# A change to a kernel

A Trainium2 kernel in Tile. Each change is traced through the code before it is run; then its result is given, and at the end why.

## The inputs

From the reference program:

~~~python
kernel_name = 'mk_conv_preact_d2_conv_nchw256_c8e142'
def setup_inputs(seed: int = 0):
    np.random.seed(seed)
    _w = jnp.asarray
    def _rec_inputs():
        import jax
        import jax.numpy as jnp
        _gk = jax.random.key(seed)
        x = -0.0003482 + 1 * jax.random.normal(jax.random.fold_in(_gk, 1), (8, 256, 96, 96), jnp.float32)
        return x
    x = _rec_inputs()
    def _L0_conv_setup():
        import jax, jax.numpy as jnp
        import numpy as np
        NUM_HEADS = 8
        EPS = 1e-12
        def pconv(x, w, b=None):
            y = jnp.einsum('bchw,oc->bohw', x, w)
            if b is not None:
                y = y + b[None, :, None, None]
            return y
        def l2_normalize_lastdim(z):
            n = jnp.sqrt(jnp.sum(jnp.real(z * jnp.conj(z)), axis=-1, keepdims=True))
            return z / jnp.maximum(n, EPS)
        key = jax.random.key(seed)
        ks = jax.random.split(key, 9)
        b, c, h, w = (8, 256, 96, 96)
        scale = 0.02
        x = jax.random.normal(ks[0], (b, c, h, w), dtype=jnp.float32)
        w1 = jax.random.normal(ks[1], (c, c), dtype=jnp.float32) * scale
        b1 = jax.random.normal(ks[2], (c,), dtype=jnp.float32) * scale
        w2 = jax.random.normal(ks[3], (c, c), dtype=jnp.float32) * scale
        b2 = jax.random.normal(ks[4], (c,), dtype=jnp.float32) * scale
        w3 = jax.random.normal(ks[5], (c, c), dtype=jnp.float32) * scale
        b3 = jax.random.normal(ks[6], (c,), dtype=jnp.float32) * scale
        w_out = jax.random.normal(ks[7], (c, c), dtype=jnp.float32) * scale
        temperature = jnp.ones((NUM_HEADS, 1, 1), dtype=jnp.float32)
        return {'x': x, 'w1': w1, 'b1': b1, 'w2': w2, 'b2': b2, 'w3': w3, 'b3': b3, 'w_out': w_out, 'temperature': temperature}
    _L0_conv_all = _L0_conv_setup()
    _L0_conv_in = {k: v for k, v in _L0_conv_all.items() if k in ('w1', 'b1', 'w2', 'b2', 'w3', 'b3', 'w_out', 'temperature', )}
    del _L0_conv_all
    def _L1_conv_setup():
        import jax, jax.numpy as jnp
        import numpy as np
        EPS = 1e-06
        key = jax.random.key(seed)
        ks = jax.random.split(key, 7)
        B, C, H, W = (8, 256, 128, 128)
        ratio = 8
        d = C // ratio
        x = jax.random.normal(ks[0], (B, C, H, W), dtype=jnp.float32)
        Wq = jax.random.normal(ks[1], (d, C), dtype=jnp.float32) * 0.05
        bq = jax.random.normal(ks[2], (d,), dtype=jnp.float32) * 0.05
        Wk = jax.random.normal(ks[3], (d, C), dtype=jnp.float32) * 0.05
        bk = jax.random.normal(ks[4], (d,), dtype=jnp.float32) * 0.05
        Wv = jax.random.normal(ks[5], (C, C), dtype=jnp.float32) * 0.05
        bv = jax.random.normal(ks[6], (C,), dtype=jnp.float32) * 0.05
        return {'x': x, 'Wq': Wq, 'bq': bq, 'Wk': Wk, 'bk': bk, 'Wv': Wv, 'bv': bv}
    _L1_conv_all = _L1_conv_setup()
    _L1_conv_in = {k: v for k, v in _L1_conv_all.items() if k in ('Wq', 'bq', 'Wk', 'bk', 'Wv', 'bv', )}
    del _L1_conv_all
    return {
        "x": x,
        "L0_conv_w1": _L0_conv_in["w1"],
        "L0_conv_b1": _L0_conv_in["b1"],
        "L0_conv_w2": _L0_conv_in["w2"],
        "L0_conv_b2": _L0_conv_in["b2"],
        "L0_conv_w3": _L0_conv_in["w3"],
        "L0_conv_b3": _L0_conv_in["b3"],
        "L0_conv_w_out": _L0_conv_in["w_out"],
        "L0_conv_temperature": _L0_conv_in["temperature"],
        "L1_conv_Wq": _L1_conv_in["Wq"],
        "L1_conv_bq": _L1_conv_in["bq"],
        "L1_conv_Wk": _L1_conv_in["Wk"],
        "L1_conv_bk": _L1_conv_in["bk"],
        "L1_conv_Wv": _L1_conv_in["Wv"],
        "L1_conv_bv": _L1_conv_in["bv"],
    }
~~~

## The kernel

This version passes the check below. Parts that the changes do not touch are left out, as marked.

~~~python
from contextlib import ExitStack
from math import pi, sin
import concourse.bass as bass
import concourse.tile as tile
from concourse import mybir
from concourse.masks import make_identity
from concourse._compat import with_exitstack
F32 = mybir.dt.float32
AF = mybir.ActivationFunctionType
ALU = mybir.AluOpType
AX = mybir.AxisListType
P = 128
KC = 2
HEAD = 32
D = 32
ROWS = 8
TR = 6
T0 = 4
NZ = 33
NH = 8
GN_EPS = 1e-5
NORM_EPS = 1e-12
KSUM_EPS = 1e-6
@with_exitstack
def two_layer_kernel(ctx: ExitStack, tc: tile.TileContext, x, w1t, b1, w2t, b2, w3, b3, wot, temp,
                     wqt, bq, wkt, bk, wvt, bv, gavg, gmat, tmat, out):
    nc = tc.nc
    B, C, H, W = x.shape
    HW = H * W
    NT = H // ROWS
    TW = ROWS * W
    CH = 384
    PR = CH // W
    NC = HW // CH
    NB = 4
    NS = NC // NB
    assert C == KC * P and H == W and TW == 2 * CH and NT == 2 * NS and NC == 2 * NT and W <= P and H % TR == 0
    const = ctx.enter_context(tc.tile_pool(name="const", bufs=1))
    one = ctx.enter_context(tc.tile_pool(name="one", bufs=1))
    two = ctx.enter_context(tc.tile_pool(name="two", bufs=2))
    three = ctx.enter_context(tc.tile_pool(name="three", bufs=3))
    ring = ctx.enter_context(tc.tile_pool(name="ring", bufs=4))
    psum = ctx.enter_context(tc.tile_pool(name="psum", bufs=5, space=bass.MemoryType.PSUM))
    dram = ctx.enter_context(tc.tile_pool(name="dram", bufs=1, space=bass.MemoryType.DRAM))
    pacc = ctx.enter_context(tc.tile_pool(name="pacc", bufs=3, space=bass.MemoryType.PSUM))
    x_v = x.rearrange("b (k p) h w -> b p k (h w)", p=P)
    out_v = out.rearrange("b (k p) h w -> b p k (h w)", p=P)
    arenas = [const.tile([P, KC, HW], F32, name=f"arena{i}") for i in range(2)]
    def x_of(b):
        return arenas[b % 2]
    def y_of(b):
        return arenas[1 - b % 2]
    def x_col(h):
        if h < H // 2:
            t, r = divmod(h, PR)
        elif h == H // 2:
            t, r = 0, 2 * PR - 1
        else:
            t = (H - h) // PR
            r = 2 * PR - 1 - (H - h) % PR
        return ((NT - 1 - t) * ROWS + r) * W
    def chunk_rows(c):
        t, half = NT - 1 - c // 2, c % 2
        if not half:
            return [(PR * t, PR)]
        return [(H - PR * t - PR + 1, PR)] if t else [(H - PR + 1, PR - 1), (H // 2, 1)]
    def acc_tile(name):
        return pacc.tile([P, 512], F32, tag="acc", name=name)
    def ring_tile(name):
        return ring.tile([P, 6 * C], F32, tag="ring", name=name)
    def ps_tile(name):
        return psum.tile([P, 512], F32, tag="ps", name=name)
    loaded = set()
    def load_x(b, t):
        loaded.add((b, t))
        if (b, t) == (0, NT - 1):
            for h in (H // 2 - PR, H // 2 + PR - 1, H // 2 - 2, H // 2 + 1):
                nc.sync.dma_start(out=x_of(b)[:, :, x_col(h):x_col(h) + 2 * W], in_=x_v[b, :, :, h * W:(h + 2) * W])
            return
        for c in (2 * (NT - 1 - t), 2 * (NT - 1 - t) + 1):
            for h, n in chunk_rows(c):
                nc.sync.dma_start(out=x_of(b)[:, :, x_col(h):x_col(h) + n * W], in_=x_v[b, :, :, h * W:(h + n) * W])
# ... lines 83 to 87 left out
    ident = const.tile([P, P], F32, name="ident")
    make_identity(nc, ident)
    ones = const.tile([P, P], F32, name="ones")
    nc.vector.memset(ones, 1.0)
    mask4 = const.tile([P, D + 4], F32, name="mask4")
    nc.vector.memset(mask4, 0.0)
    gsel = const.tile([P, NZ, 4], F32, name="gsel")
    nc.vector.memset(gsel, 0.0)
    esel = const.tile([P, 4], F32, name="esel")
# ... lines 97 to 102 left out
    rep4 = const.tile([P, P], F32, name="rep4")
    sel8 = const.tile([P, 8 * D], F32, name="sel8")
    NX = 6
    xT = const.tile([P, NX, 2, C + 2], F32, name="xT")
    turn = [0]
    def sum_slot():
        turn[0] += 1
        return xT[:, NX - 2 + turn[0] % 2]
    at = const.tile([P, KC, NZ + 3, NH], F32, name="at")
    nc.vector.memset(at, 0.0)
    gavg_sb = const.tile([P, P], F32, name="gavg_sb")
# ... lines 114 to 116 left out
    pw = const.tile([P, 4], F32, name="pw")
# ... lines 118 to 128 left out
    hw2 = const.tile([P, 1], F32, name="hw2")
# ... lines 130 to 132 left out
    epsb = const.tile([P, 1], F32, name="epsb")
    nc.vector.memset(epsb, GN_EPS)
    wo = const.tile([P, KC, C], F32, name="wo")
    wo_v = wot.rearrange("(n q) o -> q n o", q=HEAD)
    wkq0 = const.tile([P, KC, 2, D], F32, name="wkq0")
    for c, v in enumerate((wkt, wqt)):
        nc.scalar.dma_start(out=wkq0[:, :, c, :], in_=v.rearrange("(k p) o -> p k o", p=P))
    b12 = const.tile([P, 2, P], F32, name="b12")
    b3col = const.tile([P, KC], F32, name="b3col")
    bkq4 = const.tile([P, 2], F32, name="bkq4")
    tcol = const.tile([P, KC], F32, name="tcol")
# ... lines 144 to 160 left out
    csn = const.tile([P, 3, H], F32, name="csn")
    N = H // 2
# ... lines 163 to 168 left out
    rt = dram.tile([H, 2 * W], F32, name="rt")
    rb = dram.tile([H, 2 * W], F32, name="rb")
    rx = dram.tile([H // TR, W, TR, W + 1], F32, name="rx")
    xtd = dram.tile([2, (H // 2 - PR * T0 + 1) * W, C], F32, name="xtd")
    def tables():
# ... lines 174 to 196 left out
        load_small()
    def window(h, n, back):
        v = (rb if back else rt)[h:h + n, 0 if back else 1:]
        return bass.AP(v.tensor, v.offset, [[1, W], [2 * W, n], [1, W]])
    def turned(c, h, w):
        return xtd[c, (h - PR * T0) * W + w:]
    def stats_chunk(st, b, c):
        for k in range(KC):
            nc.vector.bn_stats(out=st[:, k, c, :], in_=x_of(b)[:, k, c * CH:(c + 1) * CH])
    def new_stats(name):
        return two.tile([P, KC, NC, 6], F32, tag="st", name=name)
    def channels(st, name):
        mv = two.tile([P, KC, 2], F32, tag="mv", name=f"mv_{name}")
        for k in range(KC):
            nc.vector.bn_aggr(out=mv[:, k, :], in_=st[:, k, :, :].rearrange("p n s -> p (n s)"))
        return mv
    def group_norm(mv, name):
        yield 2
        pm = ps_tile(f"gm_{name}")
# ... lines 216 to 218 left out
        dm = two.tile([P, KC], F32, tag="dm", name=f"dm_{name}")
        nc.vector.tensor_sub(dm, mv[:, :, 0], pm[:, 0:KC])
        dv = two.tile([P, KC], F32, tag="dv", name=f"dv_{name}")
        nc.scalar.activation(dv, dm, AF.Square)
        nmean = two.tile([P, KC], F32, tag="nmean", name=f"nmean_{name}")
# ... lines 224 to 226 left out
        sd = two.tile([P, KC], F32, tag="sd", name=f"sd_{name}")
        nc.scalar.activation(sd, pv[:, 0:KC], AF.Sqrt, bias=epsb)
        rstd = two.tile([P, KC], F32, tag="rstd", name=f"rstd_{name}")
        nc.vector.reciprocal(rstd, sd)
        return nmean, rstd, dm
    def image(t):
        return t.rearrange("p k (h w) -> p k h w", w=W)
    s0 = {}
    evicted = {}
    def pair_sums(b):
        st0 = new_stats(f"st0_{b}")
        acc = [acc_tile(f"acc{c}_{b}") for c in range(2)]
        def products(t, np_, first, last):
            for c in range(2):
                for m in range(KC):
                    mm = nc.tensor.matmul(acc[c][:, m * C:m * C + (KC - m) * P], lhsT=t[0:np_, c, m * P:(m + 1) * P],
                                          rhs=t[0:np_, c, m * P:C], start=(first and m == 0), stop=(last and c == 1),
                                          skip_group_check=True)
                    if first and m:
                        tc.keep_in_program_order(mm)
        x = x_of(b)
        w0 = one.tile([P, KC, H + 1], F32, tag="ys", name=f"w0_{b}")
# ... lines 249 to 263 left out
        back = three.tile([P, TR * (W + 1)], F32, tag="tm", name=f"back_{b}")[:, 0:2 * C].rearrange(
# ... lines 265 to 290 left out
        pending, first = None, True
        xts = []
        ahead = turn_back(0)
        for i, (t, j) in enumerate(steps):
# ... lines 295 to 300 left out
            evicted[0] = both
            if b and t >= T0:
                for c in range(2):
                    nc.sync.dma_start(out=turned(c, PR * t, 1 + P * j)[0:P], in_=both[:, c])
            eo = sum_slot()[:, :, 0:C]
            if i + 1 < len(steps):
                ahead = turn_back(i + 1)
            pool = (j if t < 5 else i < 13) if b and i < len(steps) - 5 else None
            for c, (op, on_pool) in enumerate(((ALU.add, nc.gpsimd.tensor_add), (ALU.subtract, nc.gpsimd.tensor_sub))):
                if pool or pool is None and c:
                    on_pool(eo[:, c], both[:, 0], both[:, 1])
                else:
                    nc.vector.scalar_tensor_tensor(eo[:, c], in0=pt[:, 0], scalar=pw[:, j:j + 1], in1=both[:, 1],
                                                   op0=ALU.mult, op1=op)
            if pending is not None:
                products(*pending, first, False)
                first = False
            pending = (eo, P)
            if j in (1, 2):
                stats_chunk(st0, b, 2 * (NT - 1 - t) + j - 1)
            if (t, j) == (0, 1):
                wl = ring_tile(f"wl_{b}").rearrange("p (k o) -> p k o", k=KC)
                for o, v in enumerate((w1t, w2t, w3)):
                    nc.sync.dma_start(out=wl[:, :, o * C:(o + 1) * C], in_=v.rearrange("(k p) o -> p k o", p=P))
            if b and (t, j) == (T0, 2):
                n = H // 2 - PR * T0
                pt = ps_tile(f"w0T_{b}")
                col = xts[-2][:, 0, 0]
                for k in range(KC):
                    nc.tensor.transpose(pt[0:H + 1 - PR * T0, k * P:(k + 1) * P], w0[:, k, PR * T0:H + 1], ident)
                nc.scalar.copy(col[0:H + 1 - PR * T0], pt[0:H + 1 - PR * T0, 0:C])
                for c in range(2):
                    o = c * (H // 2 + 1)
                    nc.sync.dma_start(out=xtd[c].rearrange("(h w) n -> h w n", w=W)[0:n, 0], in_=col[o:o + n])
            yield
        s0[b] = channels(st0, f"a{b}"), acc, products, pending, wl
    y0 = {}
    m0 = {}
    def attention(b):
        mv, acc, products, pending, wl = s0.pop(b)
        w12, w3n = wl[:, :, 0:2 * C], wl[:, :, 2 * C:3 * C]
        products(*pending, False, True)
        nmean, rstd, dm = yield from group_norm(mv, f"a{b}")
        scr = [ring_tile(f"scr{i}_{b}") for i in range(3)]
        dmm = two.tile([P, KC, 2], F32, tag="dmm", name=f"dmm_{b}")
        for c, v in enumerate((dm, mv[:, :, 0])):
            nc.vector.tensor_mul(dmm[:, :, c], v, rstd)
        CW = 3 * P
        odd = scr[2][:, 4 * C:4 * C + CW]
        nc.scalar.copy(odd, acc[1][:, 0:CW])
        cov = scr[2][:, 0:4 * C].rearrange("p (c n) -> p c n", c=2)
        nc.vector.tensor_add(cov[:, 0, 0:CW], acc[0][:, 0:CW], odd)
        nc.vector.tensor_sub(cov[:, 1, 0:CW], acc[0][:, 0:CW], odd)
        yield 4
        pb = ps_tile(f"qkm_{b}")
        for k in range(KC):
            for m in range(KC):
                nc.tensor.matmul(pb[32 * m:32 * m + 2, 0:2 * P], lhsT=dmm[:, k, :],
                                 rhs=w12[:, k, :].rearrange("p (c n) -> p c n", c=2)[:, :, m * P:(m + 1) * P],
                                 start=(k == 0), stop=(k == KC - 1), skip_group_check=True)
        yield 1
        qkm = [scr[1][32 * m:32 * m + 2, 0:6 * P].rearrange("p (i c n) -> p i c n", i=3, c=2) for m in range(KC)]
        for m in range(KC):
            nc.vector.tensor_add(qkm[m][:, 0], b12[32 * m:32 * m + 2],
                                 pb[32 * m:32 * m + 2, 0:2 * P].rearrange("p (c n) -> p c n", c=2))
            nc.vector.tensor_scalar_mul(qkm[m][:, 1], qkm[m][:, 0], hw2[32 * m:32 * m + 2])
            nc.vector.tensor_mul(qkm[m][:, 2], qkm[m][:, 0], qkm[m][:, 1])
        pt = ps_tile(f"covT_{b}")
        nc.tensor.transpose(pt[:, 0:P], cov[:, 1, P:2 * P], ident)
        nc.scalar.copy(cov[:, 1, CW:CW + P], pt[:, 0:P])
        nc.vector.tensor_scalar_mul(cov[:, 0, 0:P], cov[:, 0, 0:P], rstd[:, 0:1])
        nc.vector.tensor_scalar(cov[:, 0, P:2 * P], cov[:, 0, P:2 * P], scalar1=rstd[:, 0:1], scalar2=2.0,
# ... lines 373 to 376 left out
        def block(c, k, m):
            i = (0, 1, 3, 2)[2 * k + m] * P
            return cov[:, c, i:i + P]
        yield 2
        prod = scr[0][:, 0:4 * C].rearrange("p (k n) -> p k n", k=KC)
        for m in range(KC):
            pv = ps_tile(f"cw_{b}_{m}")
            for k in range(m + 1):
                nc.tensor.matmul(pv, lhsT=block(0, k, m), rhs=w12[:, k, :], start=(k == 0), stop=(k == m))
            nc.vector.scalar_tensor_tensor(prod[:, m, :], in0=pv, scalar=rstd[:, m:m + 1], in1=w12[:, m, :],
                                           op0=ALU.mult, op1=ALU.mult)
            r = slice(32 * m, 32 * m + 2)
            part = prod[r, 0, :].rearrange("p (c n) -> p c n", c=2)[:, :, m * P:(m + 1) * P]
            nc.vector.tensor_add(part, part, qkm[m][:, 2])
            yield 1
        pu = ps_tile(f"cw2_{b}")
        for m in range(KC):
            for k in range(KC):
                nc.tensor.matmul(pu[:, m * C:(m + 1) * C], lhsT=block(1, k, m), rhs=w12[:, k, C:2 * C],
                                 start=(k == 0), stop=(k == KC - 1))
        cw2 = scr[2][:, 4 * C:6 * C].rearrange("p (k n) -> p k n", k=KC)
        for m in range(KC):
            nc.scalar.activation(cw2[:, m, :], pu[:, m * C:(m + 1) * C], AF.Copy, scale=rstd[:, m:m + 1])
        yield 2
        lg = [acc_tile(f"lg{m}_{b}")[:, 0:P] for m in range(KC)]
        for m in range(KC):
            r = slice(m * P, (m + 1) * P)
            for k in range(KC):
                nc.tensor.matmul(lg[m], lhsT=w12[:, k, r], rhs=cw2[:, k, r], start=(k == 0), stop=False)
            nc.tensor.matmul(lg[m], lhsT=qkm[m][:, 1, 0], rhs=qkm[m][:, 0, 1], start=False, stop=True)
            yield 1
        pk = ps_tile(f"ssk_{b}")
        for k in range(KC):
            nc.tensor.matmul(pk[:, 0:C], lhsT=ones, rhs=prod[:, k, C:2 * C], start=(k == 0), stop=(k == KC - 1))
        rk = scr[0][:, 4 * C:5 * C]
        nc.scalar.activation(rk, pk[:, 0:C], AF.Sqrt, scale=0.5 * HW)
        nc.vector.tensor_scalar_max(rk, rk, NORM_EPS)
        nc.vector.reciprocal(rk, rk)
        yield 1
        pq = ps_tile(f"ssq_{b}")
        for m in range(KC):
            r = slice(m * P, (m + 1) * P)
            for k in range(KC):
                nc.tensor.matmul(pq[:, m:m + 1], lhsT=prod[:, k, r], rhs=ones[:, 0:1], start=(k == 0), stop=(k == KC - 1))
        rq = one.tile([P, KC], F32, tag="rq", name=f"rq_{b}")
        nc.scalar.activation(rq, pq[:, 0:KC], AF.Sqrt, scale=0.5 * HW)
        nc.vector.tensor_scalar_max(rq, rq, NORM_EPS)
        nc.vector.reciprocal(rq, rq)
        nc.vector.scalar_tensor_tensor(rq, in0=rq, scalar=0.5 * HW, in1=tcol, op0=ALU.mult, op1=ALU.mult)
        yield 4
        for m in range(KC):
            l = two.tile([P, HEAD], F32, tag="l", name=f"l_{b}_{m}")
            for j in range(4):
                s = slice(32 * j, 32 * j + 32)
                nc.vector.tensor_mul(l[s, :], lg[m][s, s], rk[s, m * P + 32 * j:m * P + 32 * j + 32])
            nc.vector.tensor_scalar_mul(l, l, rq[:, m:m + 1])
            nmax = two.tile([P, 1], F32, tag="nmax", name=f"nmax_{b}_{m}")
            nc.vector.reduce_max(nmax, l, axis=AX.X, negate=True)
            ssum = two.tile([P, 1], F32, tag="ssum", name=f"ssum_{b}_{m}")
            nc.scalar.activation(l, l, AF.Exp, bias=nmax, accum_out=ssum)
            nc.vector.reciprocal(ssum, ssum)
            sbd = scr[0][:, 5 * C + m * P:5 * C + (m + 1) * P]
            nc.gpsimd.memset(sbd, 0.0)
            for j in range(4):
                s = slice(32 * j, 32 * j + 32)
                nc.vector.tensor_scalar_mul(sbd[s, s], l[s, :], ssum[s, :])
            yield (8, 4)[m]
            pa = ps_tile(f"at_{b}_{m}")
            nc.tensor.matmul(pa[:, 0:4 * NZ], lhsT=sbd, rhs=gsel.rearrange("p n h -> p (n h)"), start=True, stop=True)
            nc.vector.tensor_copy(at[:, m, 0:NZ, 4 * m:4 * m + 4], pa[:, 0:4 * NZ].rearrange("p (n h) -> p n h", h=4))
            nc.vector.tensor_add(at[:, m, 16, 4 * m:4 * m + 4], esel, pa[:, 64:68])
        yield 1
        pg = ps_tile(f"b3_{b}")
        atf = at.rearrange("p m n h -> p m (n h)")
        for c in range(3):
            for j, r in enumerate(blocks(c)):
                for k in range(KC):
                    nc.tensor.matmul(pg[r, c:c + 1], lhsT=columns(atf, k, c, j), rhs=b3col[:, k:k + 1],
                                     start=(c == 0 and k == 0), stop=(k == KC - 1), skip_group_check=True)
        beta = one.tile([P, 3], F32, tag="beta", name=f"beta_{b}")
        nc.vector.tensor_copy(beta, pg[:, 0:3])
        yield 1
        MZ = (NZ + 3) * NH
        mz = one.tile([P, KC, MZ], F32, tag="wbig", name=f"mz_{b}")
        nc.gpsimd.memset(mz[:, :, NZ * NH:MZ], 0.0)
        for k in range(KC):
            pm = ps_tile(f"mz_{b}_{k}")
            for m in range(KC):
                nc.tensor.matmul(pm[:, 0:NZ * NH], lhsT=w3n[:, m, k * P:(k + 1) * P],
                                 rhs=at[:, m, 0:NZ].rearrange("p n h -> p (n h)"), start=(m == 0), stop=(m == KC - 1))
            nc.vector.tensor_scalar_mul(mz[:, k, 0:NZ * NH], pm[:, 0:NZ * NH], rstd[:, k:k + 1])
            yield 1
        m0[b] = mz, nmean, beta
    def columns(t, k, c, j):
        return t[:, k, c * P:(c + 1) * P] if c < 2 else t[:, k, 2 * P:2 * P + 32]
    def blocks(c):
        return [slice(0, P)] if c < 2 else [slice(32 * j, 32 * j + 32) for j in range(4)]
    def rotate(b):
        y = image(y_of(b))
        ys = one.tile([P, KC, H + 1], F32, tag="ys", name=f"ys_{b}")
        def spilled(h):
            return b > 0 and PR * T0 <= h < H - PR * T0 and h != H // 2
        def load_r(h):
            tm = three.tile([P, TR * (W + 1)], F32, tag="tm", name=f"tm_{b}_{h}")[0:W].rearrange("p (r w) -> p r w", r=TR)
            turned = H // 2 <= h < H - PR * T0
            if b > turned:
                nc.sync.dma_start(out=tm, in_=rx[h // TR])
                return tm
            lo = 0
            while lo < TR:
                back = h + lo > H // 2 and spilled(h + lo)
                hi = lo + 2
                while hi < TR and back == (h + hi > H // 2 and spilled(h + hi)):
                    hi += 2
                nc.sync.dma_start(out=tm[:, lo:hi, 0:W], in_=window(h + lo, hi - lo, back))
                lo = hi
            nc.gpsimd.tensor_copy(tm[:, :, W:W + 1], csn[0:W, 2, h:h + TR].unsqueeze(2))
            if b == turned:
                nc.sync.dma_start(out=rx[h // TR], in_=tm)
            return tm
        pieces = [TR * i for i in (15, 14, 3, 4, 0, 5, 6, 8, 7, 9, 1, 10, 11, 13, 12, 2)]
        order = [h + r for h in pieces for r in range(0, TR, 2)]
        xts = {}
        def fetch(i):
            if i < len(order) and spilled(order[i]):
                xts[i] = xT[:, i % NX]
                h = order[i]
                c = h > H // 2
                rows = turned(c, H - h - 1 if c else h, 0)[0:2 * W]
                nc.sync.dma_start(out=xts[i][0:W, :, 0:C], in_=rows.rearrange("(r w) n -> w r n", w=W))
        def step(h, due, xt=None):
            if h is not None:
                pt = ps_tile(f"xr_{b}_{h}")
            if due is not None:
                g, gt, tm = due
                back = g > H // 2 and spilled(g)
                pu = ps_tile(f"y_{b}_{g}")
            for r in range(2):
                for k in range(KC):
                    if h is not None and h + r:
                        o = x_col(h + r)
                        nc.tensor.transpose(pt[0:W, r * C + k * P:r * C + (k + 1) * P], x_of(b)[:, k, o:o + W], ident)
                    if due is not None and g + r:
                        o = (r * KC + k) * (W + 1)
                        nc.tensor.matmul(pu[:, o:o + W + 1], lhsT=gt[0:W, 1 - r if back else r, k * P:(k + 1) * P], rhs=tm[:, g % TR + r, :],
                                         start=True, stop=True)
            if due is not None:
                src = pu[:, 0:2 * KC * (W + 1)].rearrange("p (r k w) -> p k w r", r=2, k=KC)
                r = 0 if g else 1
                nc.vector.tensor_copy(ys[:, :, g + r:g + 2], src[:, :, W, r:2])
                nc.vector.tensor_copy(y[:, :, :, g + r:g + 2], src[:, :, 0:W, r:2] if back else src[:, :, W - 1::-1, r:2])
            if h is not None:
                r = 0 if h else 1
                nc.scalar.copy(xt[0:W, r:2, 0:C], pt[0:W, r * C:2 * C].rearrange("p (r n) -> p r n", n=C))
        tms = [load_r(g) for g in pieces[0:3]]
        pieces = pieces[3:]
        pending = []
        for i, h in enumerate(order):
            if i % (TR // 2) == 0:
                tm = tms.pop(0)
            if i % (TR // 2) == 2 and i > 2 and pieces:
                tms.append(load_r(pieces.pop(0)))
            if i == len(order) - TR:
                o = x_col(0)
                nc.gpsimd.tensor_copy(y[:, :, :, 0], x_of(b)[:, :, o:o + W])
                nc.gpsimd.memset(ys[:, :, 0:1], 0.0)
            if not spilled(h):
                xts[i] = xT[:, i % NX]
            step(None if spilled(h) else h, pending.pop(0) if len(pending) == 2 else None, xts[i])
            pending.append((h, xts.pop(i), tm))
            fetch(i + 3)
            yield
        for p in pending:
            step(None, p)
        y0[b] = ys
    st1s, kxt = {}, {}
    def images(b):
        mz, nmean, beta = m0.pop(b)
        ys = y0.pop(b)
        x, y = x_of(b), y_of(b)
        nc.vector.tensor_copy(ys[:, :, H:H + 1], nmean.unsqueeze(2))
        pg = ps_tile(f"zs_{b}")
        for c in range(3):
            for j, r in enumerate(blocks(c)):
                for k in range(KC):
                    mm = nc.tensor.matmul(pg[r, c * (H + 1):(c + 1) * (H + 1)], lhsT=columns(mz, k, c, j), rhs=ys[:, k, :],
                                          start=(c == 0 and k == 0), stop=(k == KC - 1), skip_group_check=True)
                    if c or k:
                        tc.keep_in_program_order(mm)
        nc.vector.tensor_add(beta.unsqueeze(2), beta.unsqueeze(2),
                             pg[:, 0:3 * (H + 1)].rearrange("p (c h) -> p c h", c=3)[:, :, H:H + 1])
        sg = [xT[:, 1, 1, 0:H], xT[:, 1, 1, H:2 * H], xT[:, 2, 0, 0:H]]
        for c in range(3):
            nc.vector.scalar_tensor_tensor(sg[c], in0=csn[:, 1, :], scalar=beta[:, c:c + 1],
                                           in1=pg[:, c * (H + 1):c * (H + 1) + H], op0=ALU.mult, op1=ALU.add)
        tab = [xT[:, 0, c, 0:2 * H].rearrange("p (t h) -> p t h", t=2) for c in range(2)]
        tab16 = xT[:, 1, 0, 0:H]
        for i, (c, o, op) in enumerate(((0, 1, ALU.add), (0, 1, ALU.subtract), (1, 0, ALU.subtract), (1, 0, ALU.add))):
            nc.vector.scalar_tensor_tensor(tab[i // 2][:, i % 2, :], in0=csn[:, 0, :], scalar=beta[:, c:c + 1], in1=sg[o],
                                           op0=ALU.mult, op1=op)
        nc.vector.tensor_scalar_mul(tab16, csn[:, 0, :], beta[:, 2:3])
        nc.vector.tensor_mul(sg[2], sg[2], sg[2])
        kxt[b] = [three.tile([P, TR * (W + 1)], F32, tag="tm", name=f"xt{i}_{b}")[:, 0:2 * (C + 2)].rearrange(
            "p (j n) -> p j n", j=2) for i in range(2)]
        for t in (*kxt[b], *(xT[:, i] for i in range(4))):
            nc.gpsimd.memset(t[:, :, C:C + 2], 1.0)
        st1 = new_stats(f"st1_{b}")
        def x_chunk(i):
            return 2 * (NT - 1 - i) if i < NT else 2 * (i - NT) + 1
        def apply(out, k, c, j, i):
            o = 0
            for h, n in chunk_rows(x_chunk(i)):
                mm = nc.tensor.matmul(out[:, o:o + n * W], lhsT=columns(mz, k, c, j), rhs=y[:, k, h * W:(h + n) * W],
                                      start=(k == 0 and o == 0), stop=(k == KC - 1), skip_group_check=True)
                if o and k == 0:
                    tc.keep_in_program_order(mm)
                o += n * W
        def project(i, e):
            c = x_chunk(i)
            n = slice(c * CH, (c + 1) * CH)
            for m in range(KC):
                po = acc_tile(f"po_{b}_{i}_{m}")
                for k in range(KC):
                    nc.tensor.matmul(po[:, 0:CH], lhsT=wo[:, k, m * P:(m + 1) * P], rhs=e[:, k, :],
                                     start=(k == 0), stop=(k == KC - 1))
                nc.vector.tensor_add(x[:, m, n], x[:, m, n], po[:, 0:CH])
            stats_chunk(st1, b, c)
        pending = []
        for i in range(NC):
            if i % 8 == 0:
                v16 = []
                p16 = [ps_tile(f"z16_{b}_{i + t}") for t in (0, 4)]
                for t in range(2):
                    for k in range(KC):
                        for j, r in enumerate(blocks(2)):
                            apply(p16[t][r], k, 2, j, i + 4 * t + j)
                for t in range(2):
                    v = two.tile([P, CH], F32, tag="v16", name=f"v16_{b}_{i + 4 * t}")
                    v3 = v.rearrange("p (q h) -> p q h", h=H)
                    nc.vector.tensor_add(v3, p16[t][:, 0:CH].rearrange("p (q h) -> p q h", h=H),
                                         tab16.unsqueeze(1).to_broadcast([P, PR, H]))
                    nc.scalar.activation(v, v, AF.Square)
                    nc.gpsimd.tensor_add(v3, v3, sg[2].unsqueeze(1).to_broadcast([P, PR, H]))
                    v16.append(v)
            if b + 1 < B and i % 2 and 3 <= i <= NT + 1:
                load_x(b + 1, NT - 1 - (i - 3) // 2)
            e = ring_tile(f"e_{b}_{i}").rearrange("p (t n) -> p t n", t=4)
            for c in range(2):
# ... lines 625 to 627 left out
                nc.vector.tensor_add(
                    e[:, 2 * c:2 * c + 2, :].rearrange("p t (q h) -> p t q h", h=H),
                    pz[:, 0:CH].rearrange("p (q h) -> p q h", h=H).unsqueeze(1).to_broadcast([P, 2, PR, H]),
                    tab[c].unsqueeze(2).to_broadcast([P, 2, PR, H]))
            nc.scalar.activation(e, e, AF.Square)
            nc.gpsimd.tensor_add(e[:, 0:2, :], e[:, 0:2, :], e[:, 2:4, :])
            nc.scalar.activation(e[:, 0:2, :], e[:, 0:2, :], AF.Sqrt)
            nc.scalar.activation(e[0:NH, 1, :], v16[i % 8 // 4][32 * (i % 4):32 * (i % 4) + NH, :], AF.Sqrt)
            pending.append((i, e))
            if len(pending) > 2:
                project(*pending.pop(0))
        for p in pending:
            yield 1.5
            project(*p)
        st1s[b] = st1
    l1 = {}
    def layer1(b):
        st1 = st1s.pop(b)
        own = ring_tile(f"own_{b}")
        bvs = own[:, C + 4:2 * C + 4]
        nc.sync.dma_start(out=bvs, in_=bv.partition_broadcast(P))
        nmean, rstd, _ = yield from group_norm(channels(st1, f"b{b}"), f"b{b}")
        wkq = one.tile([P, KC, 2, D], F32, tag="wkq", name=f"wkq_{b}")
        wvs = one.tile([P, KC, C], F32, tag="wbig", name=f"wvs_{b}")
# ... lines 652 to 660 left out
        bkqs = one.tile([P, 2], F32, tag="bkqs", name=f"bkqs_{b}")
# ... lines 662 to 664 left out
        def kq(c, s):
            k, i = ((s // 2, s % 2) if s < 4 else (0, s - 2)) if c == 0 else ((1, s + 2) if s < 4 else (0, s))
            o = HW - NS * CH + i * CH
            return y_of(b)[:, k, o:o + CH]
# ... lines 669 to 696 left out
        def softplus(c, s):
            n = slice(s * CH, (s + 1) * CH)
            z, e = kq(c, s), ex[:, c, n]
            u = two.tile([P, CH], F32, tag="v16", name=f"spu_{b}_{c}_{s}")
            nc.vector.tensor_scalar_add(u, e, 1.0)
            nc.vector.scalar_tensor_tensor(e, in0=u, scalar=1.0, in1=e, op0=ALU.subtract, op1=ALU.subtract)
            nc.scalar.activation(u, u, AF.Ln, bias=zero)
            nc.vector.tensor_sub(z, z, e)
            nc.vector.tensor_add(z, z, u)
        kx = acc_tile(f"kx_{b}")
        def add_kx(i, xt, kT):
            for j in range(NB):
                nc.tensor.matmul(kx[32 * j:32 * j + 32, 0:C + 1], lhsT=kT[:, 32 * j:32 * j + 32],
                                 rhs=xt[j // 2][:, j % 2, 0:C + 1], start=(i == 0), stop=(i == NS * CH // P - 1))
# ... lines 711 to 750 left out
        nc.vector.tensor_copy(kxs, kx[:, 0:C + 1])
        yield 0.5
        pt = ps_tile(f"kxT_{b}")
        nc.tensor.matmul(pt[:, C:C + 1], lhsT=rep4, rhs=kxs[:, C:C + 1], start=True, stop=True)
        for k in range(KC):
            nc.tensor.matmul(pt[:, k * P:(k + 1) * P], lhsT=kxs[:, k * P:(k + 1) * P], rhs=rep4, start=True, stop=True)
        ksum = one.tile([P, 1], F32, tag="ksum", name=f"ksum_{b}")
        nc.vector.tensor_copy(ksum, pt[:, C:C + 1])
        kse = one.tile([P, 1], F32, tag="kse", name=f"kse_{b}")
# ... lines 760 to 762 left out
        kxT = own[:, 2 * C + 4:3 * C + 4].rearrange("p (k n) -> p k n", k=KC)
        nc.scalar.copy(kxT.rearrange("p k n -> p (k n)"), pt[:, 0:C])
        yield 0.5
        pd = ps_tile(f"den_{b}")
        for t in range(2):
            for g in range(4):
                nc.tensor.matmul(pd[32 * g:32 * g + 32, 0:CH], lhsT=kse4[:, 4 - 4 * t:4 - 4 * t + 32],
                                 rhs=kq(1, 4 * t + g if 4 * t + g < NS else g), start=(t == 0), stop=(t == 1))
        rec = two.tile([P, CH], F32, tag="v16", name=f"rec_{b}")
        nc.vector.reciprocal(rec, pd[:, 0:CH])
        pa = ps_tile(f"am_{b}")
        for k in range(KC):
            nc.tensor.matmul(pa[:, 0:C], lhsT=kxT[:, k, :], rhs=wvs[:, k, :], start=(k == 0), stop=(k == KC - 1))
        am = own[:, 3 * C + 4:4 * C + 4]
        nc.vector.scalar_tensor_tensor(am, in0=bvs, scalar=ksum, in1=pa[:, 0:C], op0=ALU.mult, op1=ALU.add)
        yield 2
        l1[b] = x, kq, rec, am
    def output(b, x, kq, rec, am):
        def select(s, pd):
            t, g = divmod(s, 4)
            nc.tensor.matmul(pd[:, 0:CH], lhsT=sel8[32 * g:32 * g + 32, t * P:(t + 1) * P], rhs=rec[32 * g:32 * g + 32],
                             start=True, stop=True)
            return pd
        alone = b + 1 == B
        def qn(s):
            return kq(1, s) if alone or s < 2 else xT[:, s - 2].rearrange("p c n -> p (c n)")[:, 0:CH]
        def normalize(s, pd):
            nc.vector.tensor_mul(qn(s), kq(1, s), pd[:, 0:CH])
        if alone:
            pds = [select(s, (acc_tile if s else ps_tile)(f"rec_{b}_{s}")) for s in range(4)]
            normalize(0, pds[0])
        else:
            for ss in (range(4), range(4, NS)):
                pds = [select(s, ps_tile(f"rec_{b}_{s}")) for s in ss]
                for s, pd in zip(ss, pds):
                    normalize(s, pd)
                if ss[0] == 0:
                    yield 1
            load_x(b + 1, 0)
        for s in range(NS):
            for m in range(KC):
                po = []
                for j in range(NB):
                    ps = ps_tile(f"o_{b}_{s}_{m}_{j}")
                    jj = slice(32 * j, 32 * j + 32)
                    nc.tensor.matmul(ps[:, 0:CH], lhsT=am[jj, m * P:(m + 1) * P], rhs=qn(s)[jj], start=True, stop=True)
                    po.append(ps)
                for j in range(NB):
                    r = slice((NB * s + j) * CH, (NB * s + j + 1) * CH)
                    if j < NB - 1:
                        nc.vector.tensor_add(x[:, m, r], x[:, m, r], po[j][:, 0:CH])
                    else:
                        t = two.tile([P, CH], F32, tag="v16", name=f"po_{b}_{s}_{m}_{j}")
                        nc.scalar.copy(t, po[j][:, 0:CH])
                        nc.gpsimd.tensor_add(x[:, m, r], x[:, m, r], t)
                if alone and m == 0 and s + 1 < NS:
                    if s + 1 >= 4:
                        pds.append(select(s + 1, acc_tile(f"rec_{b}_{s + 1}")))
                    normalize(s + 1, pds[s + 1])
                if b + 1 < B and m and s == 1:
                    load_x(b + 1, 1)
                yield 1
            for j in range(NB):
                for h, n_ in chunk_rows(NB * s + j):
                    nc.sync.dma_start(out=out_v[b, :, :, h * W:(h + n_) * W], in_=x[:, :, x_col(h):x_col(h) + n_ * W])
    def weave(stage, other):
        due = 0
        for n in stage:
            due += n
            while due >= 1:
                next(other, None)
                due -= 1
    def finish(stage):
        for _ in stage:
            pass
    sums = pair_sums(0)
    with tc.manual_schedule(engines={mybir.EngineType.DVE, mybir.EngineType.Pool}):
        for _ in range(NT):
            next(sums)
        tables()
        finish(sums)
    turns = rotate(0)
    for b in range(B):
        with tc.manual_schedule(engines={mybir.EngineType.PE, mybir.EngineType.Pool}):
            weave(attention(b), turns)
            finish(turns)
        sums = pair_sums(b + 1) if b + 1 < B else iter(())
        weave(images(b), sums)
        weave(layer1(b), sums)
        with tc.manual_schedule(engines={mybir.EngineType.PE, mybir.EngineType.DVE, mybir.EngineType.Pool, mybir.EngineType.SP,
                                         mybir.EngineType.Activation}):
            weave(output(b, *l1.pop(b)), sums)
            if b + 1 < B:
                turns = rotate(b + 1)
                finish(sums)
_OUT = ((8, 256, 96, 96), 'float32')
def kernel(x, L0_conv_w1, L0_conv_b1, L0_conv_w2, L0_conv_b2, L0_conv_w3, L0_conv_b3, L0_conv_w_out,
           L0_conv_temperature, L1_conv_Wq, L1_conv_bq, L1_conv_Wk, L1_conv_bk, L1_conv_Wv, L1_conv_bv):
    import numpy as _np
    import concourse.bacc as _bacc
    import concourse.tile as _tile
    from concourse import mybir as _mybir
    from concourse.bass_utils import run_bass_kernel_spmd as _run
    def t(a):
        return _np.ascontiguousarray(_np.asarray(a).T)
# ... lines 868 to 870 left out
    a = 2 * _np.pi * (_np.outer(_np.arange(32), _np.arange(32)) % 32) / 32
    gmat = _np.concatenate([_np.kron(_np.eye(4), f(a) / 32) for f in (_np.cos, _np.sin)], axis=1)
    gmat = gmat.astype(_np.float32)
    a = 2 * _np.pi * _np.arange(9216) / 9216
    n = _np.arange(96)
    t_ = _np.arange(9216)
    ph = a[(n[:, None] * t_[None, :]) % 9216]
    dre, dim = _np.cos(ph).mean(0), _np.sin(ph).mean(0)
    ti = (96 * (n[None, None, :] - n[:, None, None]) + n[None, :, None]) % 9216
    tmat = _np.concatenate([-dim[ti], dre[ti], dim[ti]], axis=2).astype(_np.float32)
    ins = [
        ("x", x), ("w1t", t(L0_conv_w1)), ("b1", L0_conv_b1), ("w2t", t(L0_conv_w2)), ("b2", L0_conv_b2),
# ... lines 883 to 885 left out
    ]
    nc = _bacc.Bacc("TRN2", target_bir_lowering=False, num_devices=1)
    arrays, args = {}, []
    for name, a in ins:
        a = _np.ascontiguousarray(a)
        arrays[f"in_{name}_dram"] = a
        args.append(nc.dram_tensor(f"in_{name}_dram", a.shape, _mybir.dt.from_np(a.dtype),
                                   kind="ExternalInput").ap())
    shape, dtype = _OUT
    args.append(nc.dram_tensor("out_0_dram", shape, _mybir.dt.from_np(_np.dtype(dtype)),
# ... lines 896 to 901 left out
~~~

## The check

Each version is built for the chip and then run in the instruction-level simulator with its race detector on. The run must end, and the outputs must be finite and agree with the reference within bounds. A version can fail by a data race, a semaphore race, a deadlock, NaN or inf, wrong values, a read of memory that it has not written, or a refusal by the build. The simulator fills memory that was never written with NaN and refuses most reads of bytes that still belong to an earlier tile. Tile gives a tile its slot at its first write; tiles of one tag take their slots in the order in which the code first writes them, while other ready work may be reordered; a deadlock over slots is found when the kernel is built. The race detector takes semaphore waits and drains, with what follows from them, as order. Queue order serves between TensorE's matmuls and transposes, except in the row-tile case below; on another engine it does not order a compute instruction's write after an earlier compute instruction's read, whatever the distance. It also counts as data races, when nothing orders them, two engines on one PSUM bank and 32-partition quadrant, reads included; two matmuls from different row tiles of one tiling mode into one bank and quadrant; and two Pool instructions in which different Q7 cores both read or both write the same 16 partitions, the cores being counted from each operand's start partition. A wait on an engine's compute instruction covers its earlier compute instructions. Most reads of SBUF or PSUM bytes last written under another tensor's name are refused, padding included.

## Change 1, to the kernel above

~~~diff
--- before.py
+++ after.py
@@ -398,12 +398,12 @@
         for m in range(KC):
             nc.scalar.activation(cw2[:, m, :], pu[:, m * C:(m + 1) * C], AF.Copy, scale=rstd[:, m:m + 1])
         yield 2
-        lg = [acc_tile(f"lg{m}_{b}")[:, 0:P] for m in range(KC)]
+        lgs = acc_tile(f"lg_{b}")[:, 0:C].rearrange("p (m n) -> p m n", m=KC)
         for m in range(KC):
             r = slice(m * P, (m + 1) * P)
-            for k in range(KC):
-                nc.tensor.matmul(lg[m], lhsT=w12[:, k, r], rhs=cw2[:, k, r], start=(k == 0), stop=False)
-            nc.tensor.matmul(lg[m], lhsT=qkm[m][:, 1, 0], rhs=qkm[m][:, 0, 1], start=False, stop=True)
+            for i, (u, v) in enumerate(([(w12[:, k, r], cw2[:, k, r]) for k in range(KC)]
+                                        + [(qkm[m][:, 1, 0], qkm[m][:, 0, 1])])[::2 * m - 1]):
+                nc.tensor.matmul(lgs[:, m], lhsT=u, rhs=v, start=(m == 0 and i == 0), stop=(i == KC), skip_group_check=True)
             yield 1
         pk = ps_tile(f"ssk_{b}")
         for k in range(KC):
@@ -423,29 +423,45 @@
         nc.vector.tensor_scalar_max(rq, rq, NORM_EPS)
         nc.vector.reciprocal(rq, rq)
         nc.vector.scalar_tensor_tensor(rq, in0=rq, scalar=0.5 * HW, in1=tcol, op0=ALU.mult, op1=ALU.mult)
-        yield 4
+        yield 3
+        ls = two.tile([P, KC, HEAD], F32, tag="l", name=f"l_{b}")
+        rk3 = rk.rearrange("p (m n) -> p m n", m=KC)
+        for j in range(4):
+            s = slice(32 * j, 32 * j + 32)
+            nc.vector.tensor_mul(ls[s], lgs[s, :, s], rk3[s, :, s])
+        nc.vector.tensor_mul(ls, ls, rq.unsqueeze(2).to_broadcast([P, KC, HEAD]))
+        nmax = two.tile([P, KC], F32, tag="nmax", name=f"nmax_{b}")
+        nc.vector.reduce_max(nmax, ls, axis=AX.X, negate=True)
+        ssum = two.tile([P, KC], F32, tag="ssum", name=f"ssum_{b}")
         for m in range(KC):
-            l = two.tile([P, HEAD], F32, tag="l", name=f"l_{b}_{m}")
-            for j in range(4):
-                s = slice(32 * j, 32 * j + 32)
-                nc.vector.tensor_mul(l[s, :], lg[m][s, s], rk[s, m * P + 32 * j:m * P + 32 * j + 32])
-            nc.vector.tensor_scalar_mul(l, l, rq[:, m:m + 1])
-            nmax = two.tile([P, 1], F32, tag="nmax", name=f"nmax_{b}_{m}")
-            nc.vector.reduce_max(nmax, l, axis=AX.X, negate=True)
-            ssum = two.tile([P, 1], F32, tag="ssum", name=f"ssum_{b}_{m}")
-            nc.scalar.activation(l, l, AF.Exp, bias=nmax, accum_out=ssum)
-            nc.vector.reciprocal(ssum, ssum)
-            sbd = scr[0][:, 5 * C + m * P:5 * C + (m + 1) * P]
-            nc.gpsimd.memset(sbd, 0.0)
-            for j in range(4):
-                s = slice(32 * j, 32 * j + 32)
-                nc.vector.tensor_scalar_mul(sbd[s, s], l[s, :], ssum[s, :])
-            yield (8, 4)[m]
-            pa = ps_tile(f"at_{b}_{m}")
-            nc.tensor.matmul(pa[:, 0:4 * NZ], lhsT=sbd, rhs=gsel.rearrange("p n h -> p (n h)"), start=True, stop=True)
-            nc.vector.tensor_copy(at[:, m, 0:NZ, 4 * m:4 * m + 4], pa[:, 0:4 * NZ].rearrange("p (n h) -> p n h", h=4))
-            nc.vector.tensor_add(at[:, m, 16, 4 * m:4 * m + 4], esel, pa[:, 64:68])
-        yield 1
+            nc.scalar.activation(ls[:, m], ls[:, m], AF.Exp, bias=nmax[:, m:m + 1], accum_out=ssum[:, m:m + 1])
+        nc.vector.reciprocal(ssum, ssum)
+        sbd = scr[0][:, 5 * C:6 * C].rearrange("p (m n) -> p m n", m=KC)
+        nc.gpsimd.memset(sbd, 0.0)
+        for j in range(4):
+            s = slice(32 * j, 32 * j + 32)
+            nc.vector.tensor_mul(sbd[s, :, s], ls[s], ssum[s].unsqueeze(2).to_broadcast([HEAD, KC, HEAD]))
+        yield 9
+        pa = ps_tile(f"at_{b}").rearrange("p (m n) -> p m n", m=KC)
+        for m in range(KC):
+            nc.tensor.matmul(pa[:, m, 0:4 * NZ], lhsT=sbd[:, m], rhs=gsel.rearrange("p n h -> p (n h)"), start=(m == 0), stop=True,
+                             skip_group_check=True)
+        for m in range(KC):
+            nc.vector.tensor_copy(at[:, m, 0:NZ, 4 * m:4 * m + 4], pa[:, m, 0:4 * NZ].rearrange("p (n h) -> p n h", h=4))
+            nc.vector.tensor_add(at[:, m, 16, 4 * m:4 * m + 4], esel, pa[:, m, 64:68])
+        yield 3
+        MZ = (NZ + 3) * NH
+        mz = one.tile([P, KC, MZ], F32, tag="wbig", name=f"mz_{b}")
+        nc.gpsimd.memset(mz[:, :, NZ * NH:MZ], 0.0)
+        for k in range(KC):
+            pm = ps_tile(f"mz_{b}_{k}")
+            for m in range(KC):
+                nc.tensor.matmul(pm[:, 0:NZ * NH], lhsT=w3n[:, m, k * P:(k + 1) * P],
+                                 rhs=at[:, m, 0:NZ].rearrange("p n h -> p (n h)"), start=(m == 0), stop=(m == KC - 1))
+            nc.vector.tensor_scalar_mul(mz[:, k, 0:NZ * NH], pm[:, 0:NZ * NH], rstd[:, k:k + 1])
+            yield 1
+        m0[b] = mz, nmean
+    def b3_part(b):
         pg = ps_tile(f"b3_{b}")
         atf = at.rearrange("p m n h -> p m (n h)")
         for c in range(3):
@@ -455,18 +471,7 @@
                                      start=(c == 0 and k == 0), stop=(k == KC - 1), skip_group_check=True)
         beta = one.tile([P, 3], F32, tag="beta", name=f"beta_{b}")
         nc.vector.tensor_copy(beta, pg[:, 0:3])
-        yield 1
-        MZ = (NZ + 3) * NH
-        mz = one.tile([P, KC, MZ], F32, tag="wbig", name=f"mz_{b}")
-        nc.gpsimd.memset(mz[:, :, NZ * NH:MZ], 0.0)
-        for k in range(KC):
-            pm = ps_tile(f"mz_{b}_{k}")
-            for m in range(KC):
-                nc.tensor.matmul(pm[:, 0:NZ * NH], lhsT=w3n[:, m, k * P:(k + 1) * P],
-                                 rhs=at[:, m, 0:NZ].rearrange("p n h -> p (n h)"), start=(m == 0), stop=(m == KC - 1))
-            nc.vector.tensor_scalar_mul(mz[:, k, 0:NZ * NH], pm[:, 0:NZ * NH], rstd[:, k:k + 1])
-            yield 1
-        m0[b] = mz, nmean, beta
+        m0[b] += beta,
     def columns(t, k, c, j):
         return t[:, k, c * P:(c + 1) * P] if c < 2 else t[:, k, 2 * P:2 * P + 32]
     def blocks(c):
@@ -494,7 +499,7 @@
             if b == turned:
                 nc.sync.dma_start(out=rx[h // TR], in_=tm)
             return tm
-        pieces = [TR * i for i in (15, 14, 3, 4, 0, 5, 6, 8, 7, 9, 1, 10, 11, 13, 12, 2)]
+        pieces = [TR * i for i in (15, 14, 3, 4, 0, 5, 6, 1, 7, 8, 13, 9, 10, 2, 11, 12)]
         order = [h + r for h in pieces for r in range(0, TR, 2)]
         xts = {}
         def fetch(i):
@@ -504,7 +509,7 @@
                 c = h > H // 2
                 rows = turned(c, H - h - 1 if c else h, 0)[0:2 * W]
                 nc.sync.dma_start(out=xts[i][0:W, :, 0:C], in_=rows.rearrange("(r w) n -> w r n", w=W))
-        def step(h, due, xt=None):
+        def step(h, due, xt=None, on_scalar=False):
             if h is not None:
                 pt = ps_tile(f"xr_{b}_{h}")
             if due is not None:
@@ -524,7 +529,8 @@
                 src = pu[:, 0:2 * KC * (W + 1)].rearrange("p (r k w) -> p k w r", r=2, k=KC)
                 r = 0 if g else 1
                 nc.vector.tensor_copy(ys[:, :, g + r:g + 2], src[:, :, W, r:2])
-                nc.vector.tensor_copy(y[:, :, :, g + r:g + 2], src[:, :, 0:W, r:2] if back else src[:, :, W - 1::-1, r:2])
+                (nc.scalar.copy if on_scalar else nc.vector.tensor_copy)(
+                    y[:, :, :, g + r:g + 2], src[:, :, 0:W, r:2] if back else src[:, :, W - 1::-1, r:2])
             if h is not None:
                 r = 0 if h else 1
                 nc.scalar.copy(xt[0:W, r:2, 0:C], pt[0:W, r * C:2 * C].rearrange("p (r n) -> p r n", n=C))
@@ -542,7 +548,8 @@
                 nc.gpsimd.memset(ys[:, :, 0:1], 0.0)
             if not spilled(h):
                 xts[i] = xT[:, i % NX]
-            step(None if spilled(h) else h, pending.pop(0) if len(pending) == 2 else None, xts[i])
+            due = pending.pop(0) if len(pending) == 2 else None
+            step(None if spilled(h) else h, due, xts[i], due is not None and spilled(due[0]) and spilled(h) and i % 2)
             pending.append((h, xts.pop(i), tm))
             fetch(i + 3)
             yield
@@ -846,6 +853,7 @@
         with tc.manual_schedule(engines={mybir.EngineType.PE, mybir.EngineType.Pool}):
             weave(attention(b), turns)
             finish(turns)
+            b3_part(b)
         sums = pair_sums(b + 1) if b + 1 < B else iter(())
         weave(images(b), sums)
         weave(layer1(b), sums)
~~~

### Trace

1. Hunks in order.
- a. `lg0`/`lg1` become one "acc" tile `lgs` [P,2,128], one PSUM bank, one `start`; term order reversed for m=0.
- b. Softmax is batched over m: `ls` [P,2,32], `nmax`, `ssum` [P,2], `sbd` = scr[0][5C:6C]; one "ps" tile `pa` for both m; yields 3, 9, 3.
- c. The `mz` block moves up; `pg`/`beta` move to `b3_part`; `m0[b] += beta,`.
- d. New `pieces` order in `rotate`: touches "tm" slots, xT slots, `rx`.
- e. `step` gains `on_scalar`: the copy from `pu` into `y` may go to ScalarE.
- f. `on_scalar` = `due` spilled, `h` spilled, i odd.
- g. `b3_part(b)` is called after `finish(turns)`.

2. Accumulation into `lgs`. The list is [w12·cw2 k=0, w12·cw2 k=1, qkm]. For m=0 the step is -1: qkm[0] (start), k=1, k=0 (stop). For m=1 the step is 1: k=0, k=1, qkm[1] (stop), none with start.
Does m=1 add onto stale data? The output partitions are the lhsT columns: `qkm[m][:, 1, 0]` is [2, P], so all 128 partitions are written. The Trainium skill, PSUM — Partial Sum Buffer, states that a first matmul clears the bits of the whole bank on the quadrants it writes, and that a later group on disjoint columns may omit the flag and overwrite. m=0 uses columns 0..127 and m=1 uses 128..255, both in one 2 KiB bank. The first m=1 matmul therefore overwrites, provided it follows the start.
It does follow: `attention` runs under `tc.manual_schedule(engines={PE, Pool})`, and matmuls complete in program order. Woven rotate matmuls use other live tiles, hence other banks.

3. Row tiles into the `lgs` bank. qkm[0] sits on partitions 0..1, qkm[1] on 32..33: two row tiles of a 32-row mode, now in one bank. Is that the counted race? PE sequence: qkm0 (row tile 0), two 128-row matmuls, a woven rotate step, two 128-row matmuls, qkm1 (row tile 1).
The reversal puts four full-array matmuls between the pair. The check counts "different row tiles of one tiling mode", and queue order does not serve across row tiles. Whether the intervening full-row matmuls order the pair is not settled by a printed line, and the Trainium skill does not say. One route to order exists: the woven step's PE work waits on other engines, but such waits lead back to earlier PE work, not surely to qkm0. This stays open as a possible race.

4. Batched softmax shapes. `lgs[s, :, s]` is [32,2,32]; `rk3[s, :, s]` is the old `rk[s, m*P+32j:...]` for both m. One PSUM input, one SBUF input, same start partition: legal. `rk` is scr[0][4C:5C], fully written by the Sqrt. `ls` is written on all four quadrants before `tensor_mul(ls, ls, rq...)`. `reduce_max` on axis X gives [P,2]. Both columns of `ssum` are written by `accum_out` before the reciprocal. `sbd[s, :, s]`, `ls[s]`, `ssum[s]` start in the same quadrant, and `sbd` is zeroed over all 256 columns first. Tag "l" grows from 128 to 256 bytes per slot, a small growth. The values equal the old ones.

5. `pa`: [P,512] split as [P,2,256]; 4*NZ = 132 columns at 0..131 and 256..387. `start=(m == 0)` clears the bank on 128 partitions, and m=1 overwrites disjoint columns, in PE order. Only VectorE reads it, after the writes. `pa[:, m, 64:68]` matches n=16. This closes.

6. Moved `b3_part`. It reads `at`, written before `mz`, and `b3col`. The next writer of `at` is attention(b+1), later. `m0[b]` is set before `finish(turns)`, since `weave` runs `attention` to its end; the tuple is (mz, nmean, beta), as `images` unpacks it. `beta` of b-1 is last read in images(b-1). It remains inside the manual schedule, so the start flags of `pg` keep their order.

7. New `pieces` for b>0. PR = 4, PR*T0 = 16, so spilled rows are 16..79 except 48. The list is a permutation of 0..15. Steps: i=0..5 are h=90,92,94,84,86,88; i=6..11 are 18..28; i=12..14 are 0,2,4.
`fetch(i+3)` begins at index 3, and indices 0..2 are unspilled, so each `xts[i]` exists. Slot (i+3)%6 was last used by step i-3, whose matmul is issued at step i-1, before the fetch. `i == len(order) - TR` = 42 is independent of the order.
`rx[h // TR]` is keyed by piece: written at `b == turned`, read when `b > turned`. "tm" has 3 slots; the load at i%3==2 replaces the piece whose last due step (index i-3) ran at i-1. The order matters to neither.

8. `on_scalar`, b=1. At i=9, h=24 and due is order[7]=20; both are spilled, so it is true. `pu` is read by VectorE (`ys` copy, `src[:, :, W, r:2]`) and then by ScalarE (`y` copy, `src[:, :, W - 1::-1, r:2]`). Both read the same bank on all 128 partitions.
Do two engines read one bank unordered? Neither read depends on the other by data. The bank belongs to one Tile tensor, though, and Tile serializes any same-bank pair of two engines within a tensor, so the ScalarE copy waits on the VectorE copy. That closes the collision, at a cost in time only.
Operand: PSUM fp32 read with a last-but-one step of -1 for g=20; ScalarE may read PSUM. Whether it takes a backward step, the Trainium skill does not say for this engine. For back rows, e.g. i=29 (piece 8, h=52, due order[27]=48 unspilled, false) and i=35 (h=58, due 54, true), the pattern is forward. The written `y` elements are the same as before. With h spilled, no other ScalarE copy occurs in that step.
Writes to `y` from two engines hit different columns g, g+1 within interleaved rows; Tile tracks them and later readers wait on both.

9. Slots and weave. Yields after `lgs`: old 4+8+4+1+1, new 3+9+3, so fewer rotate steps are woven and the rest run in `finish`. "acc": acc0 and acc1 are read before `lgs`; one tile fewer than before against 3 slots. "ps" (5 slots): each attention tile's readers are issued before the next yield, `pa` included; a rotate step holds at most `pt` and `pu`. The ScalarE wait on VectorE points backward in program order, so no cycle forms. The left-out parts (group_norm, turn_back, load_small) are not touched by the diff.

10. Weighing. No fault is certain. The possible ones rank: first, the two qkm matmuls from row tiles 0 and 1 in the `lgs` bank (step 3), a data race if the four full-row matmuls between them give no order; second, a refusal of the backward ScalarE read. The riskiest access is the qkm pair, and the line that stands against it is `[::2 * m - 1]`, which keeps full-array matmuls between them; that separation is in the queue only. The check's wording excepts row tiles from queue order, and before the change the pair had separate banks. No printed semaphore joins qkm0 to qkm1: `cw2` and `qkm` are ready before qkm0, so no later wait is needed. The race is forecast as slightly more likely than a pass.

Verdict before the run: it fails with a data race (chance of passing: 42 in 100).

### Result

The version failed with a data race.

~~~text
PsumBankConflict: PSUM bank conflict (core 0): PE WRITE(lg_0_1161) and the earlier PE WRITE(lg_0_1161) both use PSUM bank 6, partitions 0-31, and nothing orders them: the earlier instruction is PE instruction #416 and engine PE is only synchronized with PE instructions through #406. PSUM collision: two Tensor Engine matmuls from different row tiles (stationary operands at SBUF partitions 0 and 32, tiling mode 32x128) write the same PSUM bank quadrant (partitions 0-127 and 0-127) without ordering. The PE array runs different row tiles of one tiling mode concurrently; on trn2 this is NRT error 1004 (PSUM_COLLISION) at 4 or more fp32 columns per matmul and silently wrong sums at 1-2 columns.
Prior Instruction I-1162 :  PE Matmult out=[dt.float32@lg_0_1161_set:[[512, 128], [1, 128]]] in=[dt.float32@scr1_0_965_set+128:[[1536, 2], [1, 128]], dt.float32@scr1_0_965_set+256:[[1536, 2], [1, 128]]] start_tensor_calc=True stop_tensor_calc=False tile_size=(32, 128) tile_position=(0, 0) 
Current Instruction I-1182 :  PE Matmult out=[dt.float32@lg_0_1161_set+128:[[512, 128], [1, 128]]] in=[dt.float32@scr1_0_965_set+49280:[[1536, 2], [1, 128]], dt.float32@scr1_0_965_set+49408:[[1536, 2], [1, 128]]] start_tensor_calc=False stop_tensor_calc=True tile_size=(32, 128) tile_position=(32, 0) 
~~~

## Trying a fix

Step 3 found this: I-1162 is qkm[0] on row tile 0, I-1182 is qkm[1] on row tile 32, both writing lg_0_1161 in bank 6; PE is synchronized only through #406, before #416. The repair gives both rank-two terms row tile 0, keeping the merged bank.

~~~diff
--- before.py
+++ after.py
@@ -366,4 +366,7 @@
             nc.vector.tensor_scalar_mul(qkm[m][:, 1], qkm[m][:, 0], hw2[32 * m:32 * m + 2])
             nc.vector.tensor_mul(qkm[m][:, 2], qkm[m][:, 0], qkm[m][:, 1])
+        low = scr[1][0:2, 6 * P:10 * P].rearrange("p (i c n) -> p i c n", i=2, c=2)
+        nc.scalar.copy(scr[1][0:2, 6 * P:10 * P], scr[1][32:34, 0:4 * P])
+        rank = (qkm[0], low)
         pt = ps_tile(f"covT_{b}")
         nc.tensor.transpose(pt[:, 0:P], cov[:, 1, P:2 * P], ident)
@@ -403,5 +406,5 @@
             r = slice(m * P, (m + 1) * P)
             for i, (u, v) in enumerate(([(w12[:, k, r], cw2[:, k, r]) for k in range(KC)]
-                                        + [(qkm[m][:, 1, 0], qkm[m][:, 0, 1])])[::2 * m - 1]):
+                                        + [(rank[m][:, 1, 0], rank[m][:, 0, 1])])[::2 * m - 1]):
                 nc.tensor.matmul(lgs[:, m], lhsT=u, rhs=v, start=(m == 0 and i == 0), stop=(i == KC), skip_group_check=True)
             yield 1
~~~

Both short matmuls now read partitions 0 and 1, so they share a row tile and queue order serves. The copied 512 columns hold qkm[1] planes 0 and 1, and land in columns 768 to 1279 of a 1536-column slot, unused in every printed line. ScalarE already moves rows between quadrants into `e[0:NH, 1, :]`. The remaining risk is a hidden fault, such as the backward ScalarE read or the new row order; a pass is likelier. Chance of passing: 80 in 100.

The patched version passed the check.

The run confirms that the two short matmuls in one bank are accepted once both read partitions 0 and 1. The patch cures the fault and keeps the merged tile `lgs`. It costs one ScalarE copy, for which the last matmul of m=1 must now wait. That the copied columns are free rests on printed lines only; lines 373 to 376 of `attention` are left out. The result does not test the change's other hunks singly, and the patched version was not run on a chip.

## Why change 1 failed

The check's rule decides: queue order does not serve between two matmuls from different row tiles of one tiling mode into one bank and quadrant. The four full-row matmuls between the pair give queue order only. Before the change the pair wrote the separate tiles `lg0` and `lg1`, and two live tiles never share a bank.

The Trainium skill, PSUM — Partial Sum Buffer, states that colliding row tiles in one bank and quadrant raise error 1004 at four or more fp32 columns; here there are 128. Whether the intervening full-array matmuls keep the pair apart in time on a chip is unsettled (not run).

The trace in hindsight. Step 3 decided it, and step 10 ranked it first, though only as slightly likelier than a pass. The result settles the open doubt: the four full-row matmuls give no order for the detector.

Step 9 is false in one sentence: `pb` is written, then comes `yield 1`, and only then does the `tensor_add` into `qkm[m][:, 0]` read it. The conclusion stands, because `pb` with a step's `pt` and `pu` takes three of the five slots.

Step 10's ground that `cw2` is ready before qkm0 is not shown: qkm0 does not read `cw2`, and the reversal puts the first reader of `cw2` after qkm0, so that reader may still wait on ScalarE. Such a wait does not cover qkm0, because the `cw2` writes do not depend on it.

Step 8 misplaces one example: at i=29 the due row is 48, for which `back` is false, so its pattern is backward and VectorE copies it; i=35 is a right example.

The second doubt, a refusal of the backward ScalarE read of `pu`, did not occur: the patched version leaves that read alone and passed.

To carry over. When accumulation tiles are merged into one PSUM bank, list each matmul's stationary start partition and row count, and its output quadrants. Two short-K matmuls from different row tiles of one tiling mode need separate banks or quadrants, operands moved to one row tile, or a wait or an explicit drain, with what follows from them, that orders the second after the first; spacing them apart in the TensorE queue is not counted as order.
